# A change to a kernel

A Trainium2 kernel in raw Bass. Each change is traced through the code before it is run; then its result is given, and at the end why.

## The inputs

From the reference program:

~~~python
kernel_name = 'mk_recurrent_d1_jaxref_r8_22ec8c'
~~~

The reference program's inputs, by name, type and shape:

~~~text
L0_attn_x: float32 [4, 1024, 128]
L0_attn_Wqkv: float32 [384, 128]
L0_attn_Wout: float32 [128, 128]
L0_ffn_wqkv: float32 [2, 128, 1536]
L0_ffn_q_scale: float32 [2, 64]
L0_ffn_k_scale: float32 [2, 64]
L0_ffn_wo: float32 [2, 512, 128]
L0_ffn_ln_g: float32 [2, 128]
L0_ffn_ln_b: float32 [2, 128]
L0_ffn_w1: float32 [2, 128, 682]
L0_ffn_b1: float32 [2, 682]
L0_ffn_w2: float32 [2, 341, 128]
L0_ffn_b2: float32 [2, 128]
~~~

## The kernel

This version passes the check below. Parts that the changes do not touch are left out, as marked.

~~~python
from contextlib import ExitStack
import numpy as np
import concourse.bass as bass
from concourse import mybir
from concourse.alu_op_type import AluOpType as ALU
ACT = mybir.ActivationFunctionType
AX_X = mybir.AxisListType.X
F32 = mybir.dt.float32
F32R = mybir.dt.float32r
BF16 = mybir.dt.bfloat16
I32 = mybir.dt.int32
P = 128
BATCH, SEQ, DIM = 4, 1024, 128
TOKENS = BATCH * SEQ
TILES = TOKENS // P
TPB = SEQ // P
CHUNK = 512
CHUNKS = TOKENS // CHUNK
CPB = SEQ // CHUNK
ROW = SEQ + 1
DEPTH = 2
HEADS, HD, WIN = 8, 64, 64
INNER = HEADS * HD
HID = int(DIM * 4 * 2 / 3)
PARTS = [(c, min(P, HID - c)) for c in range(0, HID, P)]
NPART = len(PARTS)
AH, AHD, ABLK = 16, 8, 32
GROUPS, INGRP = 4, 4
BLKS = P // ABLK
VW = AHD + 1
NEG = -1e30
EPS = 1e-5
MAGIC = float(0x5F3759DF)
def live(n, k, count):
    return not isinstance(n, int) or 0 <= n + k < count
def wait(eng, sem, value):
    if not isinstance(value, int) or value > 0:
        eng.wait_ge(sem, value)
def steps(eng, first, start, stop, last, step):
    for n in range(first, start):
        step(n, n % 2)
    with eng.Fori(0, (stop - start) // 2) as it:
        for u in range(2):
            step(it * 2 + (start + u), (start + u) % 2)
    for n in range(stop, last + 1):
        step(n, n % 2)
def pairs(eng, count, body):
    body(0)
    with eng.Fori(1, count) as it:
        body(it)
def build(nc, a, out):
    with ExitStack() as ctx:
        def sb(name, shape, dt=F32):
            return ctx.enter_context(nc.sbuf_tensor(name, shape, dt))
        def sem(name):
            return ctx.enter_context(nc.semaphore(name))
        X = sb("X", [P, TOKENS])
        XS = [sb(f"XS{i}", [P, BATCH * ROW]) for i in range(2)]
        D = sb("D", [P, TOKENS])
        A_OUT = sb("A_OUT", [P, TOKENS])
# ... lines 61 to 72 left out
        raw = sb("raw", [P, 3 * INNER])
        wqkv = sb("wqkv", [P, 2, 3 * INNER], F32R)
# ... lines 75 to 78 left out
        raw1 = sb("raw1", [P, 2 * HID])
        w1 = sb("w1", [P, 2, 2 * HID], F32R)
        w2 = sb("w2", [P, NPART, DIM])
        vecs = sb("vecs", [P, 3])
        b1 = sb("b1", [P, 2 * NPART])
        bias1 = sb("bias1", [P, 2 * NPART])
# ... lines 85 to 98 left out
        V = sb("V", [P, 2, INNER])
        VB = sb("VB", [P, 2, INNER])
# ... lines 101 to 122 left out
        ps = ctx.enter_context(nc.psum_tensor("ps", [P, 8, CHUNK], F32))
# ... lines 124 to 127 left out
        ffn_in = sem("ffn_in")
# ... lines 129 to 136 left out
        wqkv_hi = sem("wqkv_hi")
        wqkv_made = sem("wqkv_made")
        w1_hi = sem("w1_hi")
        w1_made = sem("w1_made")
        bias_mm = sem("bias_mm")
# ... lines 142 to 145 left out
        ln_rstd = sem("ln_rstd")
# ... lines 147 to 149 left out
        xs_dma = sem("xs_dma")
# ... lines 151 to 153 left out
        ffn_a = sem("ffn_a")
# ... lines 155 to 157 left out
        x_new = sem("x_new")
# ... lines 159 to 187 left out
        l_kn = sem("l_kn")
# ... lines 189 to 192 left out
        l_tr = sem("l_tr")
# ... lines 194 to 206 left out
        l_y = sem("l_y")
# ... lines 208 to 213 left out
        def x_before_local(L):
            return CHUNKS + L * (TILES + CHUNKS)
        def x_before_ffn(L):
            return x_before_local(L) + TILES
        N_CONST = 9
        N_FFN = 3 + NPART
        NEWTON = 12
        def rstd_before(L, j):
            return NEWTON * (1 + L * CHUNKS + j)
        def xs_before_local(L):
            return 32 * (CHUNKS + L * (TILES + CHUNKS))
        def xs_before_ffn(L):
            return xs_before_local(L) + 32 * TILES
        SPLITS_BEFORE_L = [L * TILES for L in range(DEPTH)]
        def shifted(xs, j, width):
            per = SEQ // width
            return xs[:, bass.ds((j // per) * ROW + (j % per) * width, width)]
        def part(t, j, width):
            return t[:, bass.ds(j * width, width)]
        def hd(ap):
            return ap.rearrange("p (h d) -> p h d", h=HEADS)
        @block.sync
        def _(sp):
# ... lines 237 to 243 left out
            def load_attn(L):
                sp.dma_start(raw[:], a["wqkv"][L]).then_inc(attn_in, 16)
                sp.dma_start(scales[:], a["scales"][L]).then_inc(attn_in, 16)
            def load_wo(L):
                sp.dma_start(wo[:], a["wo"][L].rearrange("(c p) n -> p c n", p=P)).then_inc(wo_in, 16)
            def load_ffn(L):
                sp.dma_start(raw1[:], a["w1"][L]).then_inc(ffn_in, 16)
                for c, (u, n) in enumerate(PARTS):
                    sp.dma_start(w2[0:n, c, :], a["w2"][L, u:u + n, :]).then_inc(ffn_in, 16)
                sp.dma_start(vecs[:], a["vecs"][L]).then_inc(ffn_in, 16)
                sp.dma_start(b1[:], a["b1"][L]).then_inc(ffn_in, 16)
            def held(value):
                return value if isinstance(value, int) else sp.snap(value)
            def copy_shifted(xs, j, width, done):
                per = SEQ // width
                col, src, done = held((j // per) * ROW + (j % per) * width), held(j * width), held(done)
                late = held(col + 1)
                sp.wait_ge(x_new, done)
                sp.dma_start(xs[0:64, bass.ds(col, width)], X[0:64, bass.ds(src, width)]).then_inc(xs_dma, 16)
                sp.dma_start(xs[64:P, bass.ds(late, width)], X[64:P, bass.ds(src, width)]).then_inc(xs_dma, 16)
            load_wo(0)
            load_ffn(0)
# ... lines 266 to 269 left out
            for L in range(DEPTH):
                if L + 1 < DEPTH:
                    sp.wait_ge(wqkv_made, 1 + L)
                    load_attn(L + 1)
                def back(n, par):
                    nxt = 1 - par
                    base = L * TILES
                    turned, done = held(2 * (base + n + 1)), held(base + n + 1)
                    scored, pv1 = held(2 * (base + n)), held(base + n)
                    if live(n, 0, TILES):
                        sp.wait_ge(l_tre, turned)
                        wait(sp, l_score, scored)
                        sp.dma_start(kT[:, nxt, :, 0:WIN], kT[:, par, :, P:P + WIN]).then_inc(k_prev[nxt], 16)
                        sp.wait_ge(l_ve, done)
                        sp.dma_start(VB[64:P, par, :], V[0:64, par, :]).then_inc(v_prev[par], 16)
                        wait(sp, l_o, pv1)
                        sp.dma_start(VB[0:64, nxt, :], V[64:P, par, :]).then_inc(v_prev[nxt], 16)
                    if live(n, -2, TILES):
                        copy_shifted(XS[1], n - 2, P, x_before_local(L) + n - 1)
                if L == 0:
                    sp.wait_ge(zeros_made, 2)
                    sp.wait_ge(windows_zero, 1)
                    sp.dma_start(kT[:, 0, :, 0:WIN], kT[:, 1, :, P:P + WIN]).then_inc(k_prev[0], 16)
                    sp.dma_start(VB[0:64, 0, :], V[64:P, 1, :]).then_inc(v_prev[0], 16)
                steps(sp, 0, 2, TILES, TILES + 1, back)
                sp.wait_ge(x_new, x_before_ffn(L))
                if L + 1 < DEPTH:
                    load_wo(L + 1)
                    with sp.Fori(0, CHUNKS) as j:
                        copy_shifted(XS[0], j, CHUNK, x_before_ffn(L) + 1 + j)
                    load_ffn(L + 1)
            for half in range(2):
                sp.dma_start(part(x_in, half, TOKENS // 2), part(a["xT"], half, TOKENS // 2)).then_inc(gate_x, 16)
            with sp.Fori(0, CHUNKS) as j:
                col, made = held(j * CHUNK), held(j + 1)
                sp.wait_ge(gate_out, made)
                sp.dma_start(out[:, bass.ds(col, CHUNK)], x_in[:, bass.ds(col, CHUNK)]).then_inc(stored, 16)
            sp.wait_ge(k_prev[0], 16 * (TILES * DEPTH // 2 + 1))
            sp.wait_ge(v_prev[0], 32 * TILES * DEPTH // 2 + 16)
            sp.wait_ge(stored, 16 * CHUNKS)
        @block.tensor
        def _(pe):
            def mm(o, l, r, start=True, stop=True):
                return nc.tensor.matmul(o, l, r, start=start, stop=stop, skip_group_check=True)
            def mm3(o, l_hi, l_lo, r_hi, r_lo):
                mm(o, l_hi, r_hi, True, False)
                mm(o, l_hi, r_lo, False, False)
                return mm(o, l_lo, r_hi, False, True)
            def turn(o, i):
                return nc.tensor.matmul(o, i, ident[:], is_transpose=True, start=True, stop=True,
                                        skip_group_check=True)
            def norm_stats(r, src):
                base = r * CHUNKS
                def step(j, par):
                    if live(j, 0, CHUNKS):
                        wait(pe, ln_centred, (base + j - 1) if not isinstance(j, int) or j > 1 else 0)
                        mm(ps[:, par, :], mean_w[:], src(j)).then_inc(ln_mean, 1)
                    if live(j, -1, CHUNKS):
                        pe.wait_ge(ln_squared, base + j)
                        for k in range(4):
                            last = mm(ps[:, 2, bass.ds((j - 1) * 4 + k, 1)], sq[:, 1 - par, k * P:(k + 1) * P], mean_c[:])
                        last.then_inc(ln_var, 1)
                steps(pe, 0, 2, CHUNKS, CHUNKS, step)
            def norm_bcast(n, par, base, bank):
                pe.wait_ge(ln_diag, base + n + 1)
                mm(ps[:, bank, :], ones[:], diag[:, par, :]).then_inc(ln_bcast, 1)
# ... lines 336 to 338 left out
            def a_project(j, par):
                if live(j, 0, CHUNKS):
                    pe.wait_ge(a_split, j + 1)
                    for c in range(4):
                        wait(pe, a_tab, 4 * j + c - 3)
                        mm3(ps[:, c, :], awt[:, 0, c * P:(c + 1) * P], awt[:, 1, c * P:(c + 1) * P],
                            split[:, par, 0, :], split[:, par, 1, :]).then_inc(a_qk_mm, 1)
                if live(j, 2, CHUNKS):
                    wait(pe, x_new, j + 1)
                    norm_bcast(j + 2, par, 0, 4 + par)
# ... lines 349 to 395 left out
            for L in range(DEPTH):
# ... lines 397 to 401 left out
                def project(c, hi, lo, made):
                    mm3(ps[:, c, :], hi, lo, wqkv[:, 0, c * INNER:(c + 1) * INNER],
                        wqkv[:, 1, c * INNER:(c + 1) * INNER]).then_inc(made, 1)
                def transposed(n, par, src, ready):
                    pe.wait_ge(ready, base + n + 1)
                    for c in range(4):
                        last = turn(ps[:, 3, c * P:(c + 1) * P], src[:, par, c * P:(c + 1) * P])
                    last.then_inc(l_tr, 1)
                def local(n, par):
# ... lines 411 to 434 left out
                    def turned_probs(grp):
                        if live(n, -1, TILES):
                            pe.wait_ge(l_prob, 2 * (base + n - 1) + grp + 1)
                            wait(pe, l_pTe, 2 * (base + n - 1) + grp)
                            for s in range(4):
                                last = turn(ps[:, 6, s * P:(s + 1) * P], prob[:, nxt, grp, s * P:(s + 1) * P])
                            last.then_inc(l_pT, 1)
# ... lines 442 to 454 left out
                    if live(n, -2, TILES):
                        if not live(n, 0, TILES):
                            pe.wait_ge(x_new, x_before_local(L) + n - 2)
                        pe.wait_ge(l_oe, base + n - 1)
                        if live(n, 0, TILES):
# ... lines 460 to 476 left out
                        last.then_inc(l_o, 1)
                def live_mask(n):
                    if isinstance(n, int):
                        return min(n % TPB, 1)
                    k = n % TPB
                    return ((k + TPB - 1) // TPB)
                steps(pe, -2, 2, TILES - 2, TILES + 1, local)
                pe.wait_ge(ffn_in, 16 * N_FFN * (L + 1))
                for c in range(2 * NPART):
                    u, n = PARTS[c % NPART]
                    u += (c // NPART) * HID
                    last = mm(ps[0:n, 7, c:c + 1], raw1[:, u:u + n], vecs[:, 1:2])
                last.then_inc(bias_mm, 1)
                pe.wait_ge(xs_dma, xs_before_ffn(L))
                pe.wait_ge(w1_made, 1 + L)
                fb, nb = L * CHUNKS, (1 + L) * CHUNKS
                def ffn(j, par):
                    def up(c):
                        if live(j, 0, CHUNKS):
                            u, n = PARTS[c]
                            for side, off in ((0, HID), (1, 0)):
                                if side == 0:
                                    wait(pe, ffn_gelu, NPART * (fb + j - 1) + c + 1)
                                else:
                                    wait(pe, ffn_hid, NPART * (fb + j - 1) + c + 1)
                                w = slice(off + u, off + u + n)
                                mm3(ps[0:n, 2 + 2 * c + side, :], w1[:, 0, w], w1[:, 1, w], split[:, par, 0, :],
                                    split[:, par, 1, :]).then_inc(ffn_a if side else ffn_g, 1)
                    if live(j, 3, CHUNKS):
                        wait(pe, ln_scaled, fb + j + 2)
                        if live(j, 2, CHUNKS):
                            pe.wait_ge(ln_rstd, rstd_before(L, j + 2) + 1)
                        mm(ps[:, 0, :], mean_w[:], shifted(XS[1], j + 3, CHUNK)).then_inc(ln_mean, 1)
                    if live(j, 0, CHUNKS):
                        pe.wait_ge(ffn_lo, fb + j + 1)
                    up(0)
                    up(1)
                    if live(j, 3, CHUNKS):
                        pe.wait_ge(ln_squared, nb + j + 4)
                        for k in range(4):
                            last = mm(ps[:, 0, k:k + 1], sq[:, 1 - par, k * P:(k + 1) * P], mean_c[:])
                        last.then_inc(ln_var, 1)
                    up(2)
                    if live(j, 2, CHUNKS):
                        if live(j, 3, CHUNKS):
                            pe.wait_ge(ln_rstd, rstd_before(L, j + 3) + 1)
                        norm_bcast(j + 2, par, nb, 0)
                    if live(j, -1, CHUNKS):
                        wait(pe, x_new, (x_before_ffn(L) + j - 1) if not isinstance(j, int) or j > 1 else 0)
                        for c, (u, n) in enumerate(PARTS):
                            pe.wait_ge(ffn_hid, NPART * (fb + j - 1) + c + 1)
                            last = mm(ps[:, 1, :], w2[0:n, c, :], hid[0:n, c, :], c == 0, c == NPART - 1)
                        last.then_inc(ffn_y, 1)
                steps(pe, -3, 3, CHUNKS - 3, CHUNKS, ffn)
        @block.scalar
        def _(act):
            def norm_stats(r):
                base = r * CHUNKS
                def step(j, par):
                    act.wait_ge(ln_centred, base + j + 1)
                    wait(act, ln_var, base + j - 1)
                    nc.scalar.activation(sq[:, par, :], part(D, j, CHUNK), ACT.Square).then_inc(ln_squared, 1)
                steps(act, 0, 2, CHUNKS, CHUNKS - 1, step)
            norm_stats(0)
            def a_project(j, par):
                act.wait_ge(x_new, j + 1)
                wait(act, a_qk_mm, 4 * (j - 1))
                nc.scalar.activation(split[:, par, 0, :], part(X, j, CHUNK), ACT.Copy).then_inc(a_hi, 1)
# ... lines 545 to 570 left out
            for L in range(DEPTH):
                base = L * TILES
                def local(n, par):
                    nxt = 1 - par
                    def square(c):
                        act.wait_ge(l_qk, 2 * (base + n + 2) + c + 1)
                        wait(act, l_norm, base + n + 2)
                        nc.scalar.activation(sq[:, c, :], ps[:, c, :], ACT.Square).then_inc(l_sq, 1)
                    def turned_probs(grp):
                        act.wait_ge(l_pT, 2 * (base + n - 1) + grp + 1)
                        nc.scalar.activation(pT[:, grp, :], ps[:, 6, :], ACT.Copy).then_inc(l_pTe, 1)
                    if live(n, 2, TILES):
                        square(0)
                    if live(n, 0, TILES):
                        act.wait_ge(l_tr, 2 * (base + n) + 1)
                        nc.scalar.activation(qT[:, par, :, :], ps[:, 3, :].rearrange("p (c t) -> p c t", c=4),
                                             ACT.Copy).then_inc(l_tre, 1)
                    if live(n, 0, TILES):
                        act.wait_ge(l_v, base + n + 1)
                        wait(act, l_o, base + n - 1)
                        if live(n, -1, TILES):
                            act.wait_ge(v_prev[nxt], 32 * ((base + n - 1) // 2 + 1))
                        nc.scalar.activation(V[:, par, :], ps[:, 2, :], ACT.Copy).then_inc(l_ve, 1)
                    if live(n, -1, TILES):
                        wait(act, l_o, base + n - 1)
                        turned_probs(0)
                    if live(n, 0, TILES):
                        act.wait_ge(l_tr, 2 * (base + n) + 2)
                        nc.scalar.activation(kT[:, par, :, WIN:WIN + P], ps[:, 3, :].rearrange("p (c t) -> p c t", c=4),
                                             ACT.Copy).then_inc(l_tre, 1)
                    if live(n, 2, TILES):
                        square(1)
                    if live(n, -1, TILES):
                        turned_probs(1)
                    if live(n, -2, TILES):
                        act.wait_ge(l_o, base + n - 1)
                        wait(act, l_y, base + n - 3)
                        nc.scalar.activation(oT[:, par, :], ps[:, 7, :], ACT.Copy).then_inc(l_oe, 1)
                    if live(n, 0, TILES):
                        for grp in range(2):
                            act.wait_ge(l_max, 2 * (base + n) + grp + 1)
                            for s in range(4):
                                nc.scalar.activation(prob[:, par, grp, s * P:(s + 1) * P],
                                                     ps[:, 4 + grp, s * P:(s + 1) * P], ACT.Exp,
                                                     bias=nmax[:, par, grp * 4 + s:grp * 4 + s + 1],
                                                     accum_out=rsum[:, par, grp * 4 + s:grp * 4 + s + 1]).then_inc(l_exp, 1)
                steps(act, -2, 4, TILES - 2, TILES + 1, local)
                fb, nb = L * CHUNKS, (1 + L) * CHUNKS
                def ffn(j, par):
                    if live(j, 3, CHUNKS):
                        act.wait_ge(ln_centred, nb + j + 4)
                        act.wait_ge(ln_var, nb + j + 2)
                        nc.scalar.activation(sq[:, 1 - par, :], part(D, j + 3, CHUNK), ACT.Square).then_inc(ln_squared, 1)
                    if live(j, 0, CHUNKS):
                        for c, (u, n) in enumerate(PARTS):
                            act.wait_ge(ffn_g, NPART * (fb + j) + c + 1)
                            wait(act, ffn_hid, NPART * (fb + j - 1) + c + 1)
                            nc.scalar.activation(gel[c][0:n, :], ps[0:n, 2 + 2 * c, :], ACT.Gelu,
                                                 bias=bias1[0:n, NPART + c:NPART + c + 1]).then_inc(ffn_gelu, 1)
                    if live(j, 2, CHUNKS):
                        act.wait_ge(ln_scaled, fb + j + 3)
                        wait(act, ffn_a, NPART * (fb + j + 1))
                        nc.scalar.activation(split[:, par, 0, :], tA[:], ACT.Copy).then_inc(ffn_hi, 1)
                act.wait_ge(w1_made, 1 + L)
                steps(act, -3, 1, CHUNKS - 3, CHUNKS - 1, ffn)
            def silu(j, par):
                act.wait_ge(x_new, x_before_ffn(DEPTH - 1) + j + 1)
                nc.scalar.activation(part(X, j, CHUNK), part(X, j, CHUNK), ACT.Silu).then_inc(gate_silu, 1)
            steps(act, 0, 0, CHUNKS, CHUNKS - 1, silu)
        @block.vector
        def _(dve):
            v = nc.vector
            def rsqrt(s, t, sem, uses, s_in, low=None):
                links = [0]
                def link(ins):
                    links[0] += 1
                    ins.then_inc(sem, 1)
                    dve.wait_ge(sem, uses * NEWTON + links[0])
# ... lines 649 to 660 left out
            def newt_u(s):
                return newt[:, 1, 0:s.shape[1]]
            def split_into(slot, src, width, made, value):
                hi, lo = split[:, slot, 0, 0:width], split[:, slot, 1, 0:width]
                v.tensor_copy(hi, src).then_inc(split_hi, 1)
                dve.wait_ge(split_hi, value + 1)
                v.tensor_tensor(lo, src, hi.bitcast(F32), ALU.subtract).then_inc(made, 1)
            def norm_stats(r, src):
                base = r * CHUNKS
                def step(j, par):
                    dve.wait_ge(ln_mean, base + j + 1)
                    v.tensor_tensor(part(D, j, CHUNK), src(j), ps[:, par, :], ALU.subtract).then_inc(ln_centred, 1)
                steps(dve, 0, 0, CHUNKS, CHUNKS - 1, step)
            def norm_rstd(r):
                dve.wait_ge(ln_var, (r + 1) * CHUNKS)
                rsqrt(rstd[:], newt[:, 0, :], ln_rstd, r, ps[:, 2, 0:TILES])
# ... lines 677 to 679 left out
            def clear_first(xs):
                for b in range(BATCH):
                    last = v.memset(xs[64:P, b * ROW:b * ROW + 1], 0.0)
                last.then_inc(zeros_made, 1)
# ... lines 684 to 694 left out
            def a_project(j, par):
                nxt = 1 - par
                def rotated(c, t):
                    if live(j, 0, CHUNKS):
                        dve.wait_ge(a_qk_mm, 4 * j + c + 1)
                        wait(dve, a_rot, 2 * j + (c // 2) - 1)
                        v.tensor_tensor(t[:], ps[:, c, :], arot[:, c % 2, bass.ds((j % CPB) * CHUNK, CHUNK)],
                                        ALU.mult).then_inc(a_tab, 1)
# ... lines 703 to 708 left out
                if live(j, 1, CHUNKS):
                    dve.wait_ge(a_hi, j + 2)
                    dve.wait_ge(x_new, j + 2)
                    v.tensor_tensor(split[:, nxt, 1, :], part(X, j + 1, CHUNK), split[:, nxt, 0, :].bitcast(F32),
                                    ALU.subtract).then_inc(a_split, 1)
# ... lines 714 to 716 left out
            def a_tile(n, par):
                nxt = 1 - par
                if live(n, 1, TILES):
                    dve.wait_ge(a_score, n + 2)
                    sc = ps[:, 0:4, 0:P].rearrange("p g (h k) -> p g h k", h=INGRP)
                    v.tensor_reduce(amax[:, nxt, :], sc, AX_X, ALU.max).then_inc(a_max, 1)
                    dve.wait_ge(a_max, n + 2)
                    wait(dve, a_pT, n)
# ... lines 725 to 738 left out
                    wait(dve, a_oT, n - 1)
                    v.tensor_tensor(oA[:, par, :].rearrange("p (h c) -> p h c", h=AH), o[:, :, 0:AHD],
                                    rinvA[:, par, :].unsqueeze(2).broadcast_to([P, AH, AHD]), ALU.mult).then_inc(a_on, 1)
            steps(dve, -1, 3, TILES - 1, TILES - 1, a_tile)
            dve.wait_ge(a_done, TILES)
            clear_first(XS[1])
            def attn_weights(L):
                dve.wait_ge(attn_in, 32 * (L + 1))
                v.tensor_copy(wqkv[:, 0, :], raw[:]).then_inc(wqkv_hi, 1)
                for i in range(2):
                    sc = scales[:, i, :].unsqueeze(1).broadcast_to([P, TPB, HD])
                    tab, rot = [t.rearrange("p i (n d) -> p i n d", d=HD) for t in (ltab, lrot)]
                    v.tensor_tensor(rot[:, 2 * i], tab[:, 2 * i], sc, ALU.mult)
                    for half in range(2):
                        d, o = slice(32 * half, 32 * half + 32), slice(32 - 32 * half, 64 - 32 * half)
                        last = v.tensor_tensor(rot[:, 2 * i + 1, :, d], tab[:, 2 * i + 1, :, d], sc[:, :, o], ALU.mult)
                dve.wait_ge(wqkv_hi, 1 + L)
                v.tensor_tensor(wqkv[:, 1, :], raw[:], wqkv[:, 0, :].bitcast(F32), ALU.subtract).then_inc(wqkv_made, 1)
            def ffn_weights(L):
                dve.wait_ge(ffn_in, 16 * N_FFN * (L + 1))
                v.tensor_scalar(w1[:, 0, :], raw1[:], vecs[:, 0:1], None, ALU.mult).then_inc(w1_hi, 1)
                dve.wait_ge(bias_mm, 1 + L)
                n_last = PARTS[-1][1]
                full = lambda t: t.rearrange("p (s c) -> p s c", s=2)[:, :, 0:NPART - 1]
                rest = lambda t: t.rearrange("p (s c) -> p s c", s=2)[0:n_last, :, NPART - 1:NPART]
                v.tensor_tensor(full(bias1[:]), full(ps[:, 7, 0:2 * NPART]), full(b1[:]), ALU.add)
                v.tensor_tensor(rest(bias1[:]), rest(ps[:, 7, 0:2 * NPART]), rest(b1[:]), ALU.add)
                dve.wait_ge(w1_hi, 1 + L)
                v.scalar_tensor_tensor(w1[:, 1, :], raw1[:], vecs[:, 0:1], w1[:, 0, :].bitcast(F32), ALU.mult,
                                       ALU.subtract).then_inc(w1_made, 1)
            attn_weights(0)
            for L in range(DEPTH):
                dve.wait_ge(wqkv_made, 1 + L)
                dve.wait_ge(xs_dma, xs_before_local(L))
                base = L * TILES
                def link(m, k, slot=0):
                    y, s, u = nt[:, 0, :], nt[:, 1, :], newt[:, 1, 0:2 * HEADS]
                    if k == 1:
                        dve.wait_ge(l_norm, base + m + 1)
                        ins = v.tensor_scalar(s, s, 1e-24, None, ALU.max)
                    else:
                        dve.wait_ge(l_newton, (base + m) * NEWTON + k - 1)
                    if k == 2:
                        ins = v.tensor_scalar(y.bitcast(I32), s.bitcast(I32), 1, None, ALU.logical_shift_right)
                    elif k == 3:
                        ins = v.tensor_scalar(y.bitcast(I32), y.bitcast(I32), -1.0, MAGIC, ALU.mult, ALU.add)
                    elif k == NEWTON:
                        ins = v.scalar_tensor_tensor(ss[:, slot, :], u, 1.5, y, ALU.add, ALU.mult)
                    elif k > 3 and k % 3 == 1:
                        ins = v.tensor_tensor(u, s, y, ALU.mult)
                    elif k > 3 and k % 3 == 2:
                        ins = v.scalar_tensor_tensor(u, u, -0.5, y, ALU.mult, ALU.mult)
                    elif k > 3:
                        ins = v.scalar_tensor_tensor(y, u, 1.5, y, ALU.add, ALU.mult)
                    ins.then_inc(l_newton, 1)
                def local(n, par):
                    nxt = 1 - par
                    def links(first, last):
                        if live(n, 2, TILES):
                            for k in range(first, last + 1):
                                link(n + 2, k)
                    def maxima(grp):
                        if live(n, 0, TILES):
                            dve.wait_ge(l_score, 2 * (base + n) + grp + 1)
                            v.tensor_reduce(nmax[:, par, 4 * grp:4 * grp + 4],
                                            ps[:, 4 + grp, :].rearrange("p (s k) -> p s k", s=4),
                                            AX_X, ALU.max, negate=True).then_inc(l_max, 1)
                    if live(n, 1, TILES):
                        wait(dve, l_km, base + n + 1)
                        dve.wait_ge(l_newton, (base + n + 2) * NEWTON)
                        v.tensor_tensor(hd(kn[:]), hd(ps[:, 1, :]),
                                        ss[:, nxt, 8:16].unsqueeze(2).broadcast_to([P, HEADS, HD]),
                                        ALU.mult).then_inc(l_kn, 1)
                        wait(dve, l_tr, 2 * (base + n) - 1)
                        dve.wait_ge(l_qm, base + n + 2)
                        v.tensor_tensor(qr[:, nxt, :], tA[:], tB[:], ALU.add).then_inc(l_qr, 1)
                    if live(n, -1, TILES):
                        dve.wait_ge(l_exp, 8 * (base + n))
                        v.reciprocal(rinv[:, nxt, 4:8], rsum[:, nxt, 4:8]).then_inc(l_rinv, 1)
                    if live(n, 2, TILES):
                        pos = ((n + 2) % TPB) * HD
                        dve.wait_ge(l_sq, 2 * (base + n + 2) + 1)
                        wait(dve, l_qr, base + n + 2)
                        v.tensor_tensor(hd(tA[:]), hd(ps[:, 0, :]), row8(0, pos, 0, HD), ALU.mult)
                        v.tensor_tensor(hd(tB[:])[:, :, 0:32], hd(ps[:, 0, :])[:, :, 32:64], row8(1, pos, 0, 32), ALU.mult)
                        v.tensor_tensor(hd(tB[:])[:, :, 32:64], hd(ps[:, 0, :])[:, :, 0:32], row8(1, pos, 32, 32),
                                        ALU.mult).then_inc(l_qm, 1)
                        v.tensor_reduce(nt[:, 1, 0:8], hd(sq[:, 0, :]), AX_X, ALU.add)
                        dve.wait_ge(l_sq, 2 * (base + n + 2) + 2)
                        v.tensor_reduce(nt[:, 1, 8:16], hd(sq[:, 1, :]), AX_X, ALU.add).then_inc(l_norm, 1)
                    links(1, 1)
                    maxima(0)
                    links(2, 2)
                    if live(n, 3, TILES):
                        wait(dve, l_v, base + n + 2)
                        split_into(nxt, shifted(XS[0], n + 3, P), P, l_split, SPLITS_BEFORE_L[L] + n + 3)
                    links(3, 4)
                    maxima(1)
                    links(5, 6)
                    if live(n, -2, TILES):
                        dve.wait_ge(l_y, base + n - 1)
                        x = part(X, n - 2, P)
                        v.tensor_tensor(x, x, ps[:, 3, 0:P], ALU.add).then_inc(x_new, 1)
                    links(7, 8)
                    links(9, 9)
                    if live(n, 0, TILES):
                        dve.wait_ge(l_exp, 8 * (base + n) + 4)
                        v.reciprocal(rinv[:, par, 0:4], rsum[:, par, 0:4]).then_inc(l_rinv, 1)
                    links(10, 11)
                    if live(n, 2, TILES):
                        wait(dve, l_qn, base + n + 1)
                        wait(dve, l_kn, base + n + 1)
                        link(n + 2, NEWTON, par)
                def row8(tab, pos, off, width):
                    return lrot[:, tab, bass.ds(pos + off, width)].unsqueeze(1).broadcast_to([P, HEADS, width])
                steps(dve, -3, 2, TILES - 4, TILES + 1, local)
                ffn_weights(L)
                if L + 1 < DEPTH:
                    attn_weights(L + 1)
                dve.wait_ge(w1_made, 1 + L)
                fb, nb = L * CHUNKS, (1 + L) * CHUNKS
                def ffn(j, par):
                    def hidden(c):
                        if live(j, -1, CHUNKS):
                            u, n = PARTS[c]
                            dve.wait_ge(ffn_gelu, NPART * (fb + j - 1) + c + 1)
                            dve.wait_ge(ffn_a, NPART * (fb + j - 1) + c + 1)
                            v.scalar_tensor_tensor(hid[0:n, c, :], ps[0:n, 3 + 2 * c, :], bias1[0:n, c:c + 1],
                                                   gel[c][0:n, :], ALU.add, ALU.mult).then_inc(ffn_hid, 1)
                    def links(first, last):
                        if live(j, 3, CHUNKS):
                            y, s, u = newt[:, 0, 0:4], newt[:, 0, 4:8], newt[:, 1, 0:4]
                            for k in range(first, last + 1):
                                if k == 1:
                                    dve.wait_ge(ln_var, nb + j + 4)
                                dve.wait_ge(ln_rstd, rstd_before(L, j + 3) + k - 1)
                                if k == 1:
                                    ins = v.tensor_scalar(s, ps[:, 0, 0:4], EPS, None, ALU.add)
                                elif k == 2:
                                    ins = v.tensor_scalar(y.bitcast(I32), s.bitcast(I32), 1, None, ALU.logical_shift_right)
                                elif k == 3:
                                    ins = v.tensor_scalar(y.bitcast(I32), y.bitcast(I32), -1.0, MAGIC, ALU.mult, ALU.add)
                                elif k % 3 == 1:
                                    ins = v.tensor_tensor(u, s, y, ALU.mult)
                                elif k % 3 == 2:
                                    ins = v.scalar_tensor_tensor(u, u, -0.5, y, ALU.mult, ALU.mult)
                                else:
                                    to = rstd[:, bass.ds((j + 3) * 4, 4)] if k == NEWTON else y
                                    ins = v.scalar_tensor_tensor(to, u, 1.5, y, ALU.add, ALU.mult)
                                ins.then_inc(ln_rstd, 1)
                    wait(dve, ffn_y, (fb + j - 1) if live(j, -1, CHUNKS) else 0)
                    hidden(0)
                    if live(j, 3, CHUNKS):
                        dve.wait_ge(ln_mean, nb + j + 4)
                        v.tensor_tensor(part(D, j + 3, CHUNK), shifted(XS[1], j + 3, CHUNK), ps[:, 0, :],
                                        ALU.subtract).then_inc(ln_centred, 1)
                    hidden(1)
                    hidden(2)
                    if live(j, -2, CHUNKS):
                        dve.wait_ge(ffn_y, fb + j - 1)
                        x = part(X, j - 2, CHUNK)
                        v.scalar_tensor_tensor(x, ps[:, 1, :], vecs[:, 2:3], x, ALU.add, ALU.add).then_inc(x_new, 1)
                    links(1, 6)
                    if live(j, 2, CHUNKS):
                        dve.wait_ge(ln_bcast, nb + j + 3)
                        wait(dve, ffn_hi, fb + j + 2)
                        wait(dve, ffn_lo, fb + j + 2)
                        v.tensor_tensor(tA[:], part(D, j + 2, CHUNK), ps[:, 0, :], ALU.mult).then_inc(ln_scaled, 1)
                    links(7, 9)
                    if live(j, 2, CHUNKS):
                        dve.wait_ge(ln_scaled, fb + j + 3)
                        dve.wait_ge(ffn_hi, fb + j + 3)
                        v.tensor_tensor(split[:, par, 1, :], tA[:], split[:, par, 0, :].bitcast(F32),
                                        ALU.subtract).then_inc(ffn_lo, 1)
                    links(10, 12)
                steps(dve, -3, 3, CHUNKS - 3, CHUNKS + 1, ffn)
            dve.wait_ge(gate_x, 32)
            def gate(j, par):
                if live(j, 0, CHUNKS):
                    dve.wait_ge(gate_silu, j + 1)
                    g = part(A_OUT, j, CHUNK)
                    v.tensor_tensor(g, g, part(X, j, CHUNK), ALU.mult).then_inc(gate_mul, 1)
                if live(j, -1, CHUNKS):
                    dve.wait_ge(gate_mul, j)
                    x = part(x_in, j - 1, CHUNK)
                    v.tensor_tensor(x, x, part(A_OUT, j - 1, CHUNK), ALU.add).then_inc(gate_out, 1)
            steps(dve, 0, 2, CHUNKS, CHUNKS, gate)
        @block.gpsimd
        def _(pool):
# ... lines 928 to 930 left out
            g.memset(kT[:, 1, :, P:P + WIN], 0.0).then_inc(windows_zero, 1)
            pool.wait_ge(const_in, 16 * N_CONST)
            for s in range(2):
                last = g.tensor_copy(vexp[:, s, :].rearrange("p (b h c) -> p b h c", h=INGRP, c=VW)[:, :, :, AHD],
                                     pmask[:].unsqueeze(1).broadcast_to([P, BLKS * GROUPS, INGRP]))
            last.then_inc(vones_made, 1)
            def norm_diag(j, slot, used):
                wait(pool, ln_bcast, used)
                g.tensor_tensor(diag[:, slot, :].rearrange("p (k t) -> p k t", k=4),
                                ident[:].unsqueeze(1).broadcast_to([P, 4, P]),
                                rstd[:, bass.ds(j * 4, 4)].unsqueeze(2).broadcast_to([P, 4, P]),
                                ALU.mult).then_inc(ln_diag, 1)
            pool.wait_ge(ln_rstd, NEWTON)
            def a_project(j, par):
                if live(j, 2, CHUNKS):
                    norm_diag(j + 2, par, j + 1)
                if live(j, 0, CHUNKS):
                    for i, (dst, s, t) in enumerate(((qA, tA, tB), (kR, kA, kB))):
                        pool.wait_ge(a_tab, 4 * j + 2 * i + 2)
                        g.tensor_tensor(part(dst, j, CHUNK), s[:], t[:], ALU.add).then_inc(a_rot, 1)
            steps(pool, -2, 0, CHUNKS - 2, CHUNKS - 1, a_project)
            pool.wait_ge(a_rot, 2 * CHUNKS)
            def a_tile(n, par):
                if live(n, 0, TILES):
                    wait(pool, a_score, n - 1)
                    g.tensor_tensor(kexp[:, par, :].rearrange("p (b h k) -> p b h k", b=BLKS, h=INGRP),
                                    part(kR, n, P).rearrange("p (b k) -> p b k", b=BLKS).unsqueeze(2)
                                    .broadcast_to([P, BLKS, INGRP, ABLK]),
                                    hmask[:].unsqueeze(1).unsqueeze(3).broadcast_to([P, BLKS, INGRP, ABLK]),
                                    ALU.mult).then_inc(a_kexp, 1)
            steps(pool, 0, 2, TILES, TILES - 1, a_tile)
            for L in range(DEPTH):
                base = L * TILES
                def row8(tab, pos, off, width):
                    return lrot[:, tab, bass.ds(pos + off, width)].unsqueeze(1).broadcast_to([P, HEADS, width])
                def normalise(m, slot, grp):
                    pool.wait_ge(l_rinv, 2 * (base + m) + grp + 1)
                    p4 = prob[:, slot, grp, :].rearrange("p (s k) -> p s k", s=4)
                    g.tensor_tensor(p4, p4, rinv[:, slot, 4 * grp:4 * grp + 4].unsqueeze(2).broadcast_to([P, 4, P]),
                                    ALU.mult).then_inc(l_prob, 1)
                def local(n, par):
                    nxt = 1 - par
                    if live(n, -1, TILES):
                        normalise(n - 1, nxt, 1)
                    if live(n, 1, TILES):
                        pos = ((n + 1) % TPB) * HD
                        pool.wait_ge(l_qr, base + n + 2)
                        g.tensor_tensor(hd(qr[:, nxt, :]), hd(qr[:, nxt, :]),
                                        ss[:, nxt, 0:8].unsqueeze(2).broadcast_to([P, HEADS, HD]),
                                        ALU.mult).then_inc(l_qn, 1)
                        pool.wait_ge(l_kn, base + n + 2)
                        wait(pool, l_kr, base + n + 1)
                        g.tensor_tensor(hd(kA[:]), hd(kn[:]), row8(2, pos, 0, HD), ALU.mult)
                        g.tensor_tensor(hd(kB[:])[:, :, 0:32], hd(kn[:])[:, :, 32:64], row8(3, pos, 0, 32), ALU.mult)
                        g.tensor_tensor(hd(kB[:])[:, :, 32:64], hd(kn[:])[:, :, 0:32], row8(3, pos, 32, 32),
                                        ALU.mult).then_inc(l_km, 1)
                        pool.wait_ge(l_km, base + n + 2)
                        wait(pool, l_tr, 2 * (base + n))
                        g.tensor_tensor(kr[:, nxt, :], kA[:], kB[:], ALU.add).then_inc(l_kr, 1)
                    if live(n, 0, TILES):
                        normalise(n, par, 0)
                steps(pool, -1, 2, TILES - 2, TILES, local)
                def ffn_norm(j, par):
                    pool.wait_ge(ln_rstd, rstd_before(L, j + 1))
                    norm_diag(j, par, (1 + L) * CHUNKS + j - 1)
                steps(pool, 0, 0, CHUNKS, CHUNKS - 1, ffn_norm)
def shape_constants():
    f = np.float32
    c = {}
    c["ident"] = np.eye(P, dtype=f)
    i = np.arange(P) % WIN
    k = np.arange(2 * WIN)
    ok = np.where(k[None] < WIN, k[None] >= i[:, None], k[None] - WIN <= i[:, None])
    first = ok & ~((np.arange(P)[:, None] < WIN) & (k[None] < WIN))
    local = [np.tile(np.where(m, 0, NEG), (1, 4)) for m in (first, ok)]
    i, k = np.arange(P) % ABLK, np.arange(ABLK)
    c["masks"] = np.concatenate(local + [np.tile(np.where(k[None] <= i[:, None], 0, NEG), (1, INGRP))], 1).astype(f)
    p = np.arange(P)
    c["hmask"] = (p[:, None] // AHD % INGRP == np.arange(INGRP)[None]).astype(f)
    c["pmask"] = (p[:, None] // ABLK == np.arange(INGRP)[None]).astype(f)
    inv = (f(1.0) / f(10000.0) ** (np.arange(0, AHD, 2, dtype=f) / f(AHD))).astype(f)
    t = (np.arange(SEQ, dtype=f)[None] * inv[p % (AHD // 2)][:, None]).astype(f)
    sign = np.where(p % AHD < AHD // 2, -1, 1).astype(f)[:, None]
    c["arot"] = np.stack([np.cos(t), np.sin(t) * sign], 1).astype(f)
    half = np.arange(0, HD, 2, dtype=f)
    inv = (f(1.0) / f(10000.0) ** (half / f(HD))).astype(f)
    t = np.arange(SEQ, dtype=f)
    fr = (t[:, None] * inv[None]).astype(f)
    b = ((half + f(0.4 * HD)) / f(1.4 * HD)).astype(f)
    power = ((t - SEQ // 2) / f(WIN // 2)).astype(f)
    sc = (b[None] ** power[:, None]).astype(f)
    two = lambda x: np.concatenate([x, x], -1)
    cos, sin, sc = two(np.cos(fr)), np.concatenate([-np.sin(fr), np.sin(fr)], -1), two(sc)
    tabs = np.stack([cos * sc * 8, sin * sc * 8, cos / sc, sin / sc]).astype(f)
    c["ltab"] = np.ascontiguousarray(tabs.reshape(4, TPB, P, HD).transpose(2, 0, 1, 3).reshape(P, 4, TPB * HD))
    return c
def kernel(L0_attn_x, L0_attn_Wqkv, L0_attn_Wout, L0_ffn_wqkv, L0_ffn_q_scale, L0_ffn_k_scale, L0_ffn_wo,
# ... lines 1028 to 1050 left out
    ins = {n: nc.dram_tensor(f"in_{n}", x.shape, mybir.dt.from_np(x.dtype), kind="ExternalInput").ap()
           for n, x in arrays.items()}
    out = nc.dram_tensor("out_T", (DIM, TOKENS), F32, kind="ExternalOutput").ap()
# ... lines 1054 to 1057 left out
~~~

## The check

Each version is built for the chip and then run in the instruction-level simulator with its race detector on. The run must end, and the outputs must be finite and agree with the reference within bounds. A version can fail by a data race, a semaphore race, a deadlock, NaN or inf, wrong values, a read of memory that it has not written, or a refusal by the build. The simulator fills memory that was never written with NaN and refuses most reads of bytes that still belong to an earlier tile.

## Change 1, to the kernel above

~~~diff
--- before.py
+++ after.py
@@ -17,6 +17,7 @@
 CHUNK = 512
 CHUNKS = TOKENS // CHUNK
 CPB = SEQ // CHUNK
+TPC = CHUNK // P
 ROW = SEQ + 1
 DEPTH = 2
 HEADS, HD, WIN = 8, 64, 64
@@ -48,6 +49,12 @@
     body(0)
     with eng.Fori(1, count) as it:
         body(it)
+def handover(local, ffn, end=(None,) * 3):
+    for k in range(3):
+        if end[k]:
+            end[k]()
+        ffn(k - 3, (k - 3) % 2)
+        local(TILES - 1 + k, (TILES - 1 + k) % 2)
 def build(nc, a, out):
     with ExitStack() as ctx:
         def sb(name, shape, dt=F32):
@@ -276,6 +283,9 @@
                     base = L * TILES
                     turned, done = held(2 * (base + n + 1)), held(base + n + 1)
                     scored, pv1 = held(2 * (base + n)), held(base + n)
+                    copied = held(xs_before_local(L) + 32 * (n - 2))
+                    if live(n, -3, TILES):
+                        sp.wait_ge(xs_dma, copied)
                     if live(n, 0, TILES):
                         sp.wait_ge(l_tre, turned)
                         wait(sp, l_score, scored)
@@ -291,7 +301,7 @@
                     sp.wait_ge(windows_zero, 1)
                     sp.dma_start(kT[:, 0, :, 0:WIN], kT[:, 1, :, P:P + WIN]).then_inc(k_prev[0], 16)
                     sp.dma_start(VB[0:64, 0, :], V[64:P, 1, :]).then_inc(v_prev[0], 16)
-                steps(sp, 0, 2, TILES, TILES + 1, back)
+                steps(sp, 0, 4, TILES, TILES + 1, back)
                 sp.wait_ge(x_new, x_before_ffn(L))
                 if L + 1 < DEPTH:
                     load_wo(L + 1)
@@ -480,16 +490,16 @@
                         return min(n % TPB, 1)
                     k = n % TPB
                     return ((k + TPB - 1) // TPB)
-                steps(pe, -2, 2, TILES - 2, TILES + 1, local)
-                pe.wait_ge(ffn_in, 16 * N_FFN * (L + 1))
-                for c in range(2 * NPART):
-                    u, n = PARTS[c % NPART]
-                    u += (c // NPART) * HID
-                    last = mm(ps[0:n, 7, c:c + 1], raw1[:, u:u + n], vecs[:, 1:2])
-                last.then_inc(bias_mm, 1)
-                pe.wait_ge(xs_dma, xs_before_ffn(L))
-                pe.wait_ge(w1_made, 1 + L)
+                steps(pe, -2, 2, TILES - 2, TILES - 2, local)
                 fb, nb = L * CHUNKS, (1 + L) * CHUNKS
+                def bias():
+                    pe.wait_ge(ffn_in, 16 * N_FFN * (L + 1))
+                    pe.wait_ge(l_kn, base + TILES)
+                    for c in range(2 * NPART):
+                        u, n = PARTS[c % NPART]
+                        u += (c // NPART) * HID
+                        last = mm(ps[0:n, 1, c:c + 1], raw1[:, u:u + n], vecs[:, 1:2])
+                    last.then_inc(bias_mm, 1)
                 def ffn(j, par):
                     def up(c):
                         if live(j, 0, CHUNKS):
@@ -503,11 +513,13 @@
                                 mm3(ps[0:n, 2 + 2 * c + side, :], w1[:, 0, w], w1[:, 1, w], split[:, par, 0, :],
                                     split[:, par, 1, :]).then_inc(ffn_a if side else ffn_g, 1)
                     if live(j, 3, CHUNKS):
+                        pe.wait_ge(xs_dma, xs_before_local(L) + 32 * TPC * (j + 4))
                         wait(pe, ln_scaled, fb + j + 2)
                         if live(j, 2, CHUNKS):
                             pe.wait_ge(ln_rstd, rstd_before(L, j + 2) + 1)
                         mm(ps[:, 0, :], mean_w[:], shifted(XS[1], j + 3, CHUNK)).then_inc(ln_mean, 1)
                     if live(j, 0, CHUNKS):
+                        pe.wait_ge(w1_made, 1 + L)
                         pe.wait_ge(ffn_lo, fb + j + 1)
                     up(0)
                     up(1)
@@ -527,7 +539,8 @@
                             pe.wait_ge(ffn_hid, NPART * (fb + j - 1) + c + 1)
                             last = mm(ps[:, 1, :], w2[0:n, c, :], hid[0:n, c, :], c == 0, c == NPART - 1)
                         last.then_inc(ffn_y, 1)
-                steps(pe, -3, 3, CHUNKS - 3, CHUNKS, ffn)
+                handover(local, ffn, (bias, None, None))
+                steps(pe, 0, 3, CHUNKS - 3, CHUNKS, ffn)
         @block.scalar
         def _(act):
             def norm_stats(r):
@@ -614,7 +627,7 @@
                                                      ps[:, 4 + grp, s * P:(s + 1) * P], ACT.Exp,
                                                      bias=nmax[:, par, grp * 4 + s:grp * 4 + s + 1],
                                                      accum_out=rsum[:, par, grp * 4 + s:grp * 4 + s + 1]).then_inc(l_exp, 1)
-                steps(act, -2, 4, TILES - 2, TILES + 1, local)
+                steps(act, -2, 4, TILES - 2, TILES - 2, local)
                 fb, nb = L * CHUNKS, (1 + L) * CHUNKS
                 def ffn(j, par):
                     if live(j, 3, CHUNKS):
@@ -631,8 +644,9 @@
                         act.wait_ge(ln_scaled, fb + j + 3)
                         wait(act, ffn_a, NPART * (fb + j + 1))
                         nc.scalar.activation(split[:, par, 0, :], tA[:], ACT.Copy).then_inc(ffn_hi, 1)
+                handover(local, ffn)
                 act.wait_ge(w1_made, 1 + L)
-                steps(act, -3, 1, CHUNKS - 3, CHUNKS - 1, ffn)
+                steps(act, 0, 1, CHUNKS - 3, CHUNKS - 1, ffn)
             def silu(j, par):
                 act.wait_ge(x_new, x_before_ffn(DEPTH - 1) + j + 1)
                 nc.scalar.activation(part(X, j, CHUNK), part(X, j, CHUNK), ACT.Silu).then_inc(gate_silu, 1)
@@ -742,16 +756,17 @@
             steps(dve, -1, 3, TILES - 1, TILES - 1, a_tile)
             dve.wait_ge(a_done, TILES)
             clear_first(XS[1])
-            def attn_weights(L):
+            def attn_tables(L):
                 dve.wait_ge(attn_in, 32 * (L + 1))
-                v.tensor_copy(wqkv[:, 0, :], raw[:]).then_inc(wqkv_hi, 1)
                 for i in range(2):
                     sc = scales[:, i, :].unsqueeze(1).broadcast_to([P, TPB, HD])
                     tab, rot = [t.rearrange("p i (n d) -> p i n d", d=HD) for t in (ltab, lrot)]
                     v.tensor_tensor(rot[:, 2 * i], tab[:, 2 * i], sc, ALU.mult)
                     for half in range(2):
                         d, o = slice(32 * half, 32 * half + 32), slice(32 - 32 * half, 64 - 32 * half)
-                        last = v.tensor_tensor(rot[:, 2 * i + 1, :, d], tab[:, 2 * i + 1, :, d], sc[:, :, o], ALU.mult)
+                        v.tensor_tensor(rot[:, 2 * i + 1, :, d], tab[:, 2 * i + 1, :, d], sc[:, :, o], ALU.mult)
+            def attn_weights(L):
+                v.tensor_copy(wqkv[:, 0, :], raw[:]).then_inc(wqkv_hi, 1)
                 dve.wait_ge(wqkv_hi, 1 + L)
                 v.tensor_tensor(wqkv[:, 1, :], raw[:], wqkv[:, 0, :].bitcast(F32), ALU.subtract).then_inc(wqkv_made, 1)
             def ffn_weights(L):
@@ -761,11 +776,12 @@
                 n_last = PARTS[-1][1]
                 full = lambda t: t.rearrange("p (s c) -> p s c", s=2)[:, :, 0:NPART - 1]
                 rest = lambda t: t.rearrange("p (s c) -> p s c", s=2)[0:n_last, :, NPART - 1:NPART]
-                v.tensor_tensor(full(bias1[:]), full(ps[:, 7, 0:2 * NPART]), full(b1[:]), ALU.add)
-                v.tensor_tensor(rest(bias1[:]), rest(ps[:, 7, 0:2 * NPART]), rest(b1[:]), ALU.add)
+                v.tensor_tensor(full(bias1[:]), full(ps[:, 1, 0:2 * NPART]), full(b1[:]), ALU.add)
+                v.tensor_tensor(rest(bias1[:]), rest(ps[:, 1, 0:2 * NPART]), rest(b1[:]), ALU.add)
                 dve.wait_ge(w1_hi, 1 + L)
                 v.scalar_tensor_tensor(w1[:, 1, :], raw1[:], vecs[:, 0:1], w1[:, 0, :].bitcast(F32), ALU.mult,
                                        ALU.subtract).then_inc(w1_made, 1)
+            attn_tables(0)
             attn_weights(0)
             for L in range(DEPTH):
                 dve.wait_ge(wqkv_made, 1 + L)
@@ -851,11 +867,7 @@
                         link(n + 2, NEWTON, par)
                 def row8(tab, pos, off, width):
                     return lrot[:, tab, bass.ds(pos + off, width)].unsqueeze(1).broadcast_to([P, HEADS, width])
-                steps(dve, -3, 2, TILES - 4, TILES + 1, local)
-                ffn_weights(L)
-                if L + 1 < DEPTH:
-                    attn_weights(L + 1)
-                dve.wait_ge(w1_made, 1 + L)
+                steps(dve, -3, 2, TILES - 4, TILES - 2, local)
                 fb, nb = L * CHUNKS, (1 + L) * CHUNKS
                 def ffn(j, par):
                     def hidden(c):
@@ -911,7 +923,16 @@
                         v.tensor_tensor(split[:, par, 1, :], tA[:], split[:, par, 0, :].bitcast(F32),
                                         ALU.subtract).then_inc(ffn_lo, 1)
                     links(10, 12)
-                steps(dve, -3, 3, CHUNKS - 3, CHUNKS + 1, ffn)
+                handover(local, ffn, (None, None, lambda: ffn_weights(L)))
+                dve.wait_ge(w1_made, 1 + L)
+                steps(dve, 0, 3, CHUNKS - 3, CHUNKS - 3, ffn)
+                if L + 1 < DEPTH:
+                    attn_tables(L + 1)
+                ffn(CHUNKS - 2, 0)
+                if L + 1 < DEPTH:
+                    attn_weights(L + 1)
+                for j in range(CHUNKS - 1, CHUNKS + 2):
+                    ffn(j, j % 2)
             dve.wait_ge(gate_x, 32)
             def gate(j, par):
                 if live(j, 0, CHUNKS):
@@ -989,11 +1010,14 @@
                         g.tensor_tensor(kr[:, nxt, :], kA[:], kB[:], ALU.add).then_inc(l_kr, 1)
                     if live(n, 0, TILES):
                         normalise(n, par, 0)
-                steps(pool, -1, 2, TILES - 2, TILES, local)
                 def ffn_norm(j, par):
-                    pool.wait_ge(ln_rstd, rstd_before(L, j + 1))
-                    norm_diag(j, par, (1 + L) * CHUNKS + j - 1)
-                steps(pool, 0, 0, CHUNKS, CHUNKS - 1, ffn_norm)
+                    if live(j, 2, CHUNKS):
+                        pool.wait_ge(l_tr, 2 * (base + TILES))
+                        pool.wait_ge(ln_rstd, rstd_before(L, j + 3))
+                        norm_diag(j + 2, par, (1 + L) * CHUNKS + j + 1)
+                steps(pool, -1, 2, TILES - 2, TILES - 2, local)
+                handover(local, ffn_norm)
+                steps(pool, 0, 0, CHUNKS - 2, CHUNKS - 3, ffn_norm)
 def shape_constants():
     f = np.float32
     c = {}
~~~

### Trace

**Step 1. The diff, hunk by hunk.**
- `TPC` = 512 // 128 = 4. `handover` interleaves ffn(-3), local(31), ffn(-2), local(32), ffn(-1), local(33), with an optional `end[k]` first.
- SP `back`: new wait on `xs_dma`; the loop start moves from 2 to 4.
- PE: local steps end at 30. `bias` writes bank 1 instead of 7 and waits on `l_kn`. The whole-phase waits on `xs_dma` and `w1_made` move into `ffn`. Handover, then ffn from 0.
- ACT: local ends at 30, handover, then `w1_made`, then ffn from 0.
- DVE: `attn_tables` is split from `attn_weights`; bias is read from bank 1; `ffn_weights` becomes `end[2]`; the tables and weights of the next layer move into the ffn tail.
- Pool: `ffn_norm` is shifted by 2, gets an `l_tr` wait, and joins the handover.

**Step 2. Trip counts.**
PE local runs -2..1, Fori 2..27+2 = 29, then 30, then 31, 32, 33. DVE local runs -3..1, Fori 2..27, then 28..30, then the handover. PE ffn: -3..-1, 0..2, one Fori trip (3, 4), 5..8. ACT: 0, Fori 1..4, 5..7. DVE: 0..2, Fori 3, 4, then 5, 6, 7, 8, 9. Pool: -2, -1, then 0..5, giving chunks 0..7. Inside a Fori `live` is always true; PE j = 4 reaches chunk 7, SP n = 4 reaches n-3 = 1. No index leaves its range.

**Step 3. Banks 0 and 1 at the entry to the handover.**
Can `bias` or the first mean overwrite q/k projections still in use? `pe.wait_ge(l_kn, base + TILES)` needs tile 31's `l_kn`, made in DVE local(30) after its bank 0 reads in local(29) and its bank 1 read. DVE waited on both `l_sq` counts there, so the ACT squares are also behind it. Bank 1 is next written at ffn(1), after `w1_made`, which follows the DVE bias reads on the same engine. The `l_kn` line closes both banks.

**Step 4. Scratch shared by both phases.**
`newt[:, 1]`: the last local link is tile 31's, and DVE local(30) waits `l_newton` at (base+32)*12 before ffn(-3) writes u. `tA`: its last local reader is the `qr` add in DVE local(30), and DVE's waits on `ln_rstd` in ffn(-3), for increments of links issued after that add, stand before ffn(-2) writes `tA`. `split`: ACT writes slot 0 in ffn(-2) after `ln_scaled`, which is behind `ln_bcast`, a PE increment in ffn(-2) after PE local(31). The Trainium skill's TensorE page says MATMULs start and complete in program order, so the projection reads are finished. `sq`: ACT ffn(-3) waits `ln_centred`, after the DVE reductions. The buffers whose declarations are left out cannot be checked for aliases.

**Step 5. Does the handover deadlock?**
PE ffn(-3) needs `ln_squared` nb+1; ACT ffn(-3) needs `ln_centred`; DVE ffn(-3) needs `ln_mean` from PE. That chain goes forward. For k = 0, ACT and DVE local(31) need PE local(31), which PE issues before ffn(-2). Pool ffn_norm(-2) waits `l_tr` 2*(base+32), from PE local(31), and its diag feeds the PE broadcast later in ffn(-2). For k = 2, DVE `ffn_weights` needs `bias_mm`, long issued. No cycle appears in the printed lines; part of PE `local` is left out.

**Step 6. Moved weights.**
`attn_tables(L + 1)` waits `attn_in`, and `attn_weights(L + 1)` follows on the same queue, so `raw` is loaded. Pool's last `lrot` reads are before `ln_diag`, hence before the broadcasts DVE consumed. This closes.

**Step 7. Banks 2 to 7 at the exit from the handover.**
Formerly DVE made `w1_made` after local(33), so the PE wait also covered DVE's last local read. Now DVE's order for k = 2 is `ffn_weights(L)` (increments `w1_made`), ffn(-1), local(33). In local(33), live(33, -2) holds: wait `l_y` base+32, then `v.tensor_tensor(x, x, ps[:, 3, 0:P], ALU.add)` reads bank 3, then `x_new`.

PE's local(33) waits `x_new` at x_before_local+31, which covers tile 30 only, and produces tile 31's y. PE then enters ffn(0). Its waits, for L = 0:
- `xs_dma` ≥ before + 512: tiles 0..15.
- `ln_scaled` ≥ 2: chunk 1, made in DVE ffn(-1).
- `ln_rstd` ≥ rstd_before(0, 2)+1: link 1 of chunk 2, also DVE ffn(-1).
- `w1_made` ≥ 1: before DVE ffn(-1).
- `ffn_lo` ≥ 1: DVE ffn(-2).
- up(0), side 0: `ffn_gelu` at 3*(-1)+1 = -2, skipped; bank 2 written.
- up(0), side 1: `ffn_hid` at -2, skipped; `ps[0:n, 3, :]` written.

Is any of these increments behind DVE's bank 3 read? All come from work before DVE local(33). For L = 1 the gelu and hid values are 22, met in the previous layer. So PE's write to bank 3 and DVE's read of tile 31's y are ordered by nothing printed. `l_y` orders only PE then DVE, not the return. The PSUM page requires the same bank × quadrant of two engines to be kept apart by a semaphore. Lines 460 to 476 are partly unseen, but a wait for tile 31's `x_new` could close this only if it stood after `l_y`.

**Step 8. The other banks at that point.**
Bank 7: ACT's copy increments `l_oe`, awaited by PE. Bank 6: ACT's work on it precedes tile 31's o through `l_pTe`, as far as printed. Banks 4 and 5: the exps precede `l_rinv`, `l_prob` and the transposes. Only bank 3 has its return edge missing.

**Step 9. `xs_dma` thresholds.**
SP now waits at before+32*(n-2), so one copy pair is in flight; n = 33 waits for tiles 0..30 and issues tile 31. PE's wait for before+1024 comes only at j = 4. SP may issue the `XS[0]` copy of chunk 0 once DVE ffn(2) raises `x_new`, which needs PE ffn(1), where only before+640 was awaited. Tile 31's 32 and chunk 0's 32 are then unordered, and either can help meet 1024. The DMA page says completion is not FIFO per issuing engine and warns about two DMAs sharing one semaphore. This is a second fault, in layer 0, met later than ffn(0).

**Step 10. Forecast.**
The removed edge is `w1_made` after the last local step. The bank 3 pair in step 7 occurs at PE ffn(0) of layer 0, before the ambiguous `xs_dma` count at j = 4. It should be reported as a data race between PE's write of `ps[0:n, 3, :]` and DVE's read of `ps[:, 3, 0:P]`. The semaphore race ranks second.

Verdict before the run: it fails with a data race (chance of passing: 8 in 100).

### Result

The version failed with a data race.

~~~text
PsumBankConflict: PSUM bank conflict (core 0): DVE READ(ps) and the earlier PE WRITE(ps) both use PSUM bank 3, partitions 0-31, and nothing orders them: the earlier instruction is PE instruction #3662 and engine DVE is only synchronized with PE instructions through #3655.
Prior Instruction I-1798 :  PE Matmult out=[dt.float32@ps_set+1536:[[4096, 128], [1, 512]]] in=[dt.float32r@split_set:[[2048, 128], [1, 512]], dt.float32r@w1_set+682:[[1364, 128], [1, 128]]] start_tensor_calc=False stop_tensor_calc=True tile_size=(128, 128) tile_position=(0, 0)  update:S[ffn_a]++1
Current Instruction I-5275 : DVE TensorTensor wait:S[l_y]>=32 out=[dt.float32@X_set+3968:[[4096, 128], [1, 128]]] in=[dt.float32@X_set+3968:[[4096, 128], [1, 128]], dt.float32@ps_set+1536:[[4096, 128], [1, 128]]] op=AluOpType.add  update:S[x_new]++1
~~~

## Trying a fix

Step 7 found this fault: PE's Matmult I-1798, with `ffn_a`, is `up(0)` side 1 of ffn(0); DVE's I-5275, waiting `l_y` >= 32, is tile 31's add. PE needs that tile's `x_new` before bank 3. Step 9's `xs_dma` overlap needs tile 31's copies landed before SP starts chunk 0.

~~~diff
--- before.py
+++ after.py
@@ -304,4 +304,5 @@
                 steps(sp, 0, 4, TILES, TILES + 1, back)
                 sp.wait_ge(x_new, x_before_ffn(L))
+                sp.wait_ge(xs_dma, xs_before_ffn(L))
                 if L + 1 < DEPTH:
                     load_wo(L + 1)
@@ -541,4 +542,5 @@
                         last.then_inc(ffn_y, 1)
                 handover(local, ffn, (bias, None, None))
+                pe.wait_ge(x_new, x_before_ffn(L))
                 steps(pe, 0, 3, CHUNKS - 3, CHUNKS, ffn)
         @block.scalar
~~~

PE now enters ffn(0) only after DVE's add of tile 31 in both layers. PE has already issued `l_y` and everything DVE ffn(-1) needs, so no cycle arises. SP's wait is met by copies it has already issued, and puts the `XS[0]` increments after those that PE counts to before+1024. The main risk left is an alias among left-out buffers used by both phases, or a further pair that the first message hid. Chance of passing: 82 in 100.

The patched version passed the check.

The simulator's check found no race and no wrong value in the patched version, which was not run on a chip. Both waits are real order, so this is a cure. PE's wait also holds back chunk 3's mean into bank 0 and bank 2's first write, which is more than bank 3 needs; just before `up(0)` would free the mean. SP's wait could follow `load_wo(L + 1)`. No run tried PE's wait without SP's, so no run shows that SP's is needed; that rests on the code.

## Why change 1 failed

The deciding rule is the PSUM page's: two engines on one bank and quadrant must be ordered by a semaphore. An order from writer to reader does not order that reader before the next writer. The page gives `PSUM_COLLISION` and wrong data for an overlap, and an early write would also destroy tile 31's y. Before the change, DVE raised `w1_made` after local(33), and PE awaited it before any ffn step.

The trace in hindsight. The forecast was right, and step 7 decided it with the exact pair in the message.

Step 9 has one incomplete detail, which understates the awaited count: chunk 0's `x_new` "needs PE ffn(1), where only before+640 was awaited". DVE ffn(2) first waits `ln_mean` at nb + 6, which PE ffn(2) raises after waiting for before + 32 × 4 × 6 = before + 768. That is still below before + 1024. Chunk 0's increments were thus ordered neither after PE's last wait nor after tile 31's increments, which that wait counts, so the fault stands in the code.

No run reported it, and none tried the second hunk without the first. The patched version orders chunk 0's increments after tile 31's; the original had PE's whole-phase wait.

Steps 5, 7 and 8 rested partly on left-out lines of PE `local`; the message settles step 7, and the pass of the patched version shows no deadlock in the handover.

To carry over. When a phase boundary is interleaved and a semaphore increment moves ahead of the last step of the old phase, list what its waiter had been covering through it, and check for each PSUM bank reused by the new phase that the other engine's last access is ordered before the first write, by that access's own increment or by a later one that is behind it.
